# A change to a kernel

A Trainium2 kernel in Tile for eight cores. Each change is traced through the code before it is run; then its result is given, and at the end why.

## The inputs

From the reference program:

~~~python
kernel_name = 'mk_adaln_d1_jaxref_r4_e93ad5'
~~~

The reference program's inputs, by name, type and shape, before any split over the cores:

~~~text
L0_attn_x: bfloat16 [4, 1024, 256]
L0_attn_W_q: bfloat16 [256, 256]
L0_attn_b_q: bfloat16 [256]
L0_attn_W_k: bfloat16 [256, 256]
L0_attn_b_k: bfloat16 [256]
L0_attn_W_v: bfloat16 [256, 256]
L0_attn_b_v: bfloat16 [256]
L0_attn_W_o: bfloat16 [256, 256]
L0_attn_b_o: bfloat16 [256]
L0_ffn_in_proj_w: bfloat16 [768, 256]
L0_ffn_in_proj_b: bfloat16 [768]
L0_ffn_out_proj_w: bfloat16 [256, 256]
L0_ffn_out_proj_b: bfloat16 [256]
L0_ffn_ln1_g: bfloat16 [256]
L0_ffn_ln1_b: bfloat16 [256]
L0_ffn_ln2_g: bfloat16 [256]
L0_ffn_ln2_b: bfloat16 [256]
L0_ffn_wg: bfloat16 [256, 8]
L0_ffn_w1: bfloat16 [8, 256, 1024]
L0_ffn_b1: bfloat16 [8, 1024]
L0_ffn_w2: bfloat16 [8, 1024, 256]
L0_ffn_b2: bfloat16 [8, 256]
L0_c: bfloat16 [4, 256]
L0_wmod: bfloat16 [256, 1536]
~~~

## The kernel

This version passes the check below. Parts that the changes do not touch are left out, as marked.

~~~python
import numpy as np
from concourse import mybir
import concourse.bass as bass
F16 = mybir.dt.float16
BF = mybir.dt.bfloat16
F32 = mybir.dt.float32
ALU = mybir.AluOpType
ACTF = mybir.ActivationFunctionType
AX = mybir.AxisListType
LN2 = float(np.log(2.0))
def input_shard_spec():
    ab = ("core_a", "core_b")
    e8 = ("core_a", "core_b", "hbm")
    return {
        "L0_attn_x": (ab, None, None),
        "L0_attn_W_q": ("hbm", None),
        "L0_attn_W_k": ("hbm", None),
        "L0_attn_W_v": ("hbm", None),
        "L0_attn_b_q": ("hbm",),
        "L0_attn_b_k": ("hbm",),
        "L0_ffn_w1": (e8, None, None),
        "L0_ffn_w2": (e8, None, None),
# ... lines 23 to 25 left out
def _tables():
# ... lines 27 to 32 left out
    rope = np.stack([cos, sin], 1).astype(np.float16)
    import ml_dtypes
    bf = ml_dtypes.bfloat16
    I = np.eye(128, dtype=np.float32)
    PA = np.zeros((128, 128), np.float32)
    PB = np.zeros((128, 128), np.float32)
# ... lines 39 to 43 left out
    causmin = np.where(tri, 3e38, 0.0)
    m0 = np.where(np.arange(128)[None, :] > np.arange(128)[:, None], -30000.0, 0.0)
    cauneg = np.where(tri, 3e38, -30000.0)
# ... lines 47 to 52 left out
    qn = np.zeros((128, 128), np.float32)
    for q in range(4):
        for e in range(2):
            col = 32 * q + (16 if e == 0 else 0)
            rows = (rr // 16) == 2 * q + e
            kn[rows, col] = 1
            qn[rows, col] = 1.05
            qn[col, col] = 0.1
    strict = (rr[:, None] < rr[None, :]).astype(np.float32)
    rev = np.tile((8 - np.arange(8))[None, :], (128, 4)).astype(np.float32)
    c16 = np.concatenate([I, qn, kn], 1).astype(np.float16)
# ... lines 64 to 67 left out
    c32 = np.stack([1 - par, par, mE, mO, -1.0 * mE, -1.0 * mO], 1).astype(np.float32)
# ... lines 69 to 72 left out
def kernel(tc, ins, outs):
    nc = tc.nc
    out = outs[0]
    A = lambda n: ins["L0_attn_" + n]
    F = lambda n: ins["L0_ffn_" + n]
    G8 = [list(range(8))]
    rope_np, cbf_np, cbf2_np, c16_np, c16b_np, c32_np, lt_np = _tables()
    from contextlib import ExitStack
    es = ExitStack()
    with es:
        sb = es.enter_context(tc.sbuf_pool(name="sb", bufs=1))
        pp = es.enter_context(tc.sbuf_pool(name="pp", bufs=4))
        wk = es.enter_context(tc.sbuf_pool(name="wk", bufs=2))
        ps = es.enter_context(tc.psum_pool(name="ps", bufs=1))
        T = lambda shape, dt, name, tag=None: sb.tile(shape, dt, name=name, tag=tag or name)
        cnt = [0]
        BUFS = {"s": 2, "x": 2, "o": 1, "d": 1}
        def PS(shape, dt=F32, tag="x"):
            cnt[0] += 1
            return ps.tile(shape, dt, name="ps%d" % cnt[0], tag=tag, bufs=BUFS[tag])
        mm = nc.tensor.matmul
        nc.scalar.preload_act_table_set("natural_log_exp_and_others")
        xt = T([128, 8, 256], BF, "xt")
        xv = A("x").rearrange("b (s p) d -> p (b s) d", p=128)
        dma = nc.sync.dma_start
        dma(out=xt[:, 0:4], in_=xv[:, 0:4])
        pid = nc.gpsimd.partition_id()
        rowsA = T([12, 128], BF, "rowsA")
        Cc = ins["L0_c"]
        nc.gpsimd.dma_start(out=rowsA[8:10], in_=Cc.rearrange("b (c p) -> (b c) p", p=128)[bass.ds((pid // 2) * 2, 2), :])
        dma(out=rowsA[0:8], in_=Cc.rearrange("b (c p) -> (b c) p", p=128))
        cbf = T([128, cbf_np.shape[1]], BF, "cbf")
        dma(out=cbf[:], in_=nc.inline_tensor(cbf_np, name="cbf_t")[:, :])
        wmod = T([128, 2, 1536], BF, "wmod")
        wmv = ins["L0_wmod"].rearrange("(c p) o -> p c o", p=128)
        dma(out=wmod[:, :, 0:512], in_=wmv[:, :, 0:512])
        c16 = T([128, c16_np.shape[1]], F16, "c16")
        dma(out=c16[:], in_=nc.inline_tensor(c16_np, name="c16_t")[:, :])
        wqkv = T([128, 3, 256], BF, "wqkv")
        for i, n in enumerate(("W_q", "W_k", "W_v")):
            nc.gpsimd.dma_start(out=wqkv[:, i], in_=A(n)[:, :])
        nc.gpsimd.dma_start(out=rowsA[10:11], in_=A("b_q").rearrange("(c p) -> c p", p=128))
        nc.gpsimd.dma_start(out=rowsA[11:12], in_=A("b_k").rearrange("(c p) -> c p", p=128))
        c32 = T([128, 6], F32, "c32")
        dma(out=c32[:], in_=nc.inline_tensor(c32_np, name="c32_t")[:, :])
        rope = T([128, 2, 1024], F16, "rope")
        ropet = nc.inline_tensor(rope_np, name="rope_t")
        dma(out=rope[:, :, 0:512], in_=ropet[:, :, 0:512])
        cbf2 = T([128, cbf2_np.shape[1]], BF, "cbf2")
        dma(out=cbf2[:], in_=nc.inline_tensor(cbf2_np, name="cbf2_t")[:, :])
        dma(out=xt[:, 4:8], in_=xv[:, 4:8])
        dma(out=rope[:, :, 512:1024], in_=ropet[:, :, 512:1024])
        rowsB = T([32, 128], BF, "rowsB")
        rb = {}
        nrow = 0
        for n, ap, k in (("b_o", A("b_o"), 2), ("b_v", A("b_v"), 2), ("g1", F("ln1_g"), 2), ("b1n", F("ln1_b"), 2),
                         ("g2", F("ln2_g"), 2), ("b2n", F("ln2_b"), 2), ("opb", F("out_proj_b"), 2),
                         ("ipb", F("in_proj_b"), 6)):
            dma(out=rowsB[nrow:nrow + k], in_=ap.rearrange("(c p) -> c p", p=128))
            rb[n] = nrow
            nrow += k
        for n, ap, k in (("eb1", F("b1"), 8), ("eb2", F("b2"), 2)):
            dma(out=rowsB[nrow:nrow + k], in_=ap.rearrange("o (c p) -> (o c) p", p=128))
            rb[n] = nrow
            nrow += k
        w1 = T([128, 2, 1024], BF, "w1", "t4")
        dma(out=w1[:], in_=F("w1").rearrange("e (c p) f -> p (e c) f", p=128))
        w2 = T([128, 8, 256], BF, "w2")
        dma(out=w2[:], in_=F("w2").rearrange("e (c p) d -> p (e c) d", p=128))
        dma(out=wmod[:, :, 512:1536], in_=wmv[:, :, 512:1536])
        wo = T([128, 2, 256], BF, "wo")
        dma(out=wo[:], in_=A("W_o").rearrange("(c p) d -> p c d", p=128))
        ipw = T([128, 6, 256], BF, "ipw")
        dma(out=ipw[:], in_=F("in_proj_w").rearrange("(c p) d -> p c d", p=128))
        opw = T([128, 2, 256], BF, "opw")
        dma(out=opw[:], in_=F("out_proj_w").rearrange("(c p) d -> p c d", p=128))
        wg = T([128, 2, 8], BF, "wg")
        dma(out=wg[:], in_=F("wg").rearrange("(c p) e -> p c e", p=128))
# ... lines 151 to 154 left out
        dma(out=c16b[:], in_=nc.inline_tensor(c16b_np, name="c16b_t")[:, :])
        Ib = cbf[:, 0:128]
        PA, PB = cbf[:, 128:256], cbf[:, 256:384]
        causmin, cauneg, m0m, blkm = (cbf2[:, 128 * k:128 * k + 128] for k in range(4))
        I16 = c16[:, 0:128]
        qnorm, knorm = c16[:, 128:256], c16[:, 256:384]
# ... lines 161 to 167 left out
        nc.vector.memset(onesv[:, 1, 16:32], 1.0)
        ones_eo = [onesv[:, 0], onesv[:, 1]]
        epsb = T([128, 1], F32, "epsb")
        nc.gpsimd.memset(epsb[:], 1e-5)
        tiny = T([128, 1], F32, "tiny")
        nc.gpsimd.memset(tiny[:], 1e-30)
        m4 = T([128, 1], F32, "m4")
        nc.gpsimd.memset(m4[:], -4.0)
        cexp = T([128, 1], F32, "cexp")
        nc.gpsimd.memset(cexp[:], 40.0)
        mpad = T([128, 2, 128], F16, "mpad")
        nc.gpsimd.memset(mpad[:], 0.0)
        Vp = T([128, 8, 8, 32], F16, "Vp")
        nc.gpsimd.memset(Vp[:], 0.0)
        colA = PS([128, 12], BF)
        nc.tensor.transpose(colA[:], rowsA[:], Ib[0:12, 0:12])
        csb = T([128, 12], F32, "csb")
        nc.vector.tensor_copy(out=csb[:], in_=colA[:])
        bqk = T([128, 2], BF, "bqk")
        nc.vector.tensor_copy(out=bqk[:], in_=colA[:, 10:12])
        ee = T([128, 10], F32, "ee")
        na = T([128, 2, 10], F32, "na")
        nc.vector.scalar_tensor_tensor(out=na[:, 0], in0=csb[:, 0:10], scalar=-1.0, in1=csb[:, 0:10], op0=ALU.mult, op1=ALU.min)
        nc.vector.tensor_scalar(out=na[:, 1], in0=csb[:, 0:10], scalar1=0.0, scalar2=None, op0=ALU.min)
        nc.scalar.activation(out=na[:], in_=na[:], func=ACTF.Exp)
# ... lines 193 to 196 left out
        nc.vector.tensor_tensor(out=silu[:], in0=csb[:, 0:10].rearrange("p (b c) -> p c b", c=2),
                                in1=ee[:].rearrange("p (b c) -> p c b", c=2), op=ALU.mult)
        modc = T([128, 12, 5], F32, "modc")
        def mods(o0, o1):
            mp = PS([128, 12, 5])
            for o in range(o0, o1):
                for c in range(2):
                    mm(mp[:, o], lhsT=wmod[:, c, o * 128:(o + 1) * 128], rhs=silu[:, c], start=(c == 0), stop=(c == 1))
            nc.vector.tensor_copy(out=modc[:, o0:o1], in_=mp[:, o0:o1])
        mods(0, 4)
        ca1 = T([128, 2], F32, "ca1")
        nc.vector.tensor_scalar(out=ca1[:], in0=modc[:, 2:4, 4], scalar1=1.0, scalar2=None, op0=ALU.add)
        bps = PS([128, 4])
        for i in range(2):
            for j, P_ in enumerate((PA, PB)):
                mm(bps[:, 2 * i + j:2 * i + j + 1], lhsT=P_, rhs=bqk[:, i:i + 1], start=True, stop=True)
        bAB = T([128, 4], F32, "bAB")
        nc.vector.tensor_copy(out=bAB[:], in_=bps[:])
        wT = T([128, 2, 5, 128], BF, "wT")
        for c in range(2):
            wp = PS([128, 5, 128], BF)
            for k, (i, P_) in enumerate(((0, PA), (0, PB), (1, PA), (1, PB), (2, Ib))):
                nc.tensor.transpose(wp[:, k], wqkv[:, i, c * 128:(c + 1) * 128], P_)
            nc.scalar.copy(out=wT[:, c], in_=wp[:])
        def rstd_of(mv, n, tag):
            r = wk.tile([128, n], F32, name="rstd_" + tag)
            nm = wk.tile([128, n], F32, name="nmr_" + tag)
            nc.scalar.activation(out=r[:], in_=mv[:, :, 1], func=ACTF.Ln, bias=epsb[:])
            nc.scalar.activation(out=r[:], in_=r[:], func=ACTF.Exp, scale=-0.5)
            nc.vector.scalar_tensor_tensor(out=nm[:], in0=mv[:, :, 0], scalar=-1.0, in1=r[:], op0=ALU.mult, op1=ALU.mult)
            return r, nm
        QT = T([128, 1024], F16, "QT")
        KT = T([128, 1024], F16, "KT")
        KM = [T([128, 1024], F16, "KE"), T([128, 1024], F16, "KO")]
        QM = [T([128, 1024], F16, "QE"), T([128, 1024], F16, "QO")]
        hT = T([128, 2, 1024], F16, "hT", "t3")
        kmx = T([128, 2], F32, "kmx")
        nc.gpsimd.memset(kmx[:], 210.0)
        def prep(c):
            t0 = 4 * c
            st = wk.tile([128, 4, 6], F32, name="bst")
            mv = wk.tile([128, 4, 2], F32, name="bmv")
# ... lines 239 to 242 left out
            xn = wk.tile([128, 4, 256], F16, name="xn")
            for i in range(4):
                if c == 0 and i % 2:
                    nc.scalar.activation(out=xn[:, i], in_=xt[:, t0 + i], func=ACTF.Identity, scale=r[:, i:i + 1], bias=nm[:, i:i + 1])
                else:
                    nc.vector.tensor_scalar(out=xn[:, i], in0=xt[:, t0 + i], scalar1=r[:, i:i + 1], scalar2=nm[:, i:i + 1],
                                            op0=ALU.mult, op1=ALU.add)
            yield
            tp = PS([128, 2, 512], F16)
            for d in range(2):
# ... lines 253 to 255 left out
            for d in range(2):
# ... lines 257 to 259 left out
                else:
                    nc.vector.tensor_scalar(out=hT[:, d, cs], in0=tp[:, d], scalar1=ca1[:, d:d + 1],
                                            scalar2=modc[:, d, 4:5], op0=ALU.mult, op1=ALU.add)
            yield
            sq = wk.tile([128, 2, 512], BF, name="sq")
            for qk, dst in ((1, KT), (0, QT)):
                ab = wk.tile([128, 2, 512], F16, name="ab")
                for j in range(2):
                    pq = PS([128, 512])
                    for d in range(2):
                        mm(pq[:], lhsT=wT[:, d, 2 * qk + j], rhs=hT[:, d, cs], start=(d == 0), stop=(d == 1))
                    if c == 0:
                        nc.scalar.activation(out=ab[:, j], in_=pq[:], func=ACTF.Identity, bias=bAB[:, 2 * qk + j:2 * qk + j + 1])
                    else:
                        nc.vector.tensor_scalar(out=ab[:, j], in0=pq[:], scalar1=bAB[:, 2 * qk + j:2 * qk + j + 1],
                                                scalar2=None, op0=ALU.add)
                nc.vector.tensor_tensor(out=ab[:], in0=ab[:], in1=rope[:, :, cs], op=ALU.mult)
                nc.vector.tensor_tensor(out=dst[:, cs], in0=ab[:, 0], in1=ab[:, 1], op=ALU.add)
                yield
                if qk == 1:
                    nc.gpsimd.tensor_tensor(out=sq[:, 1], in0=KT[:, cs], in1=KT[:, cs], op=ALU.mult)
                    for e in range(2):
                        nc.vector.tensor_scalar(out=KM[e][:, cs], in0=KT[:, cs], scalar1=c32[:, e:e + 1], scalar2=c32[:, 2 + e:3 + e],
                                                op0=ALU.mult, op1=ALU.add)
                    kp = PS([128, 512])
                    mm(kp[:], lhsT=knorm, rhs=sq[:, 1], start=True, stop=True)
                    nc.vector.tensor_reduce(out=kmx[:, c:c + 1], in_=kp[:], axis=AX.X, op=ALU.max)
                    kmc = wk.tile([128, 1], F32, name="kmc")
                    nc.vector.tensor_scalar(out=kmc[:], in0=kmx[:, 0:1], scalar1=kmx[:, 1:2], scalar2=210.0, op0=ALU.max, op1=ALU.max)
                    yield
            u0 = 256 if c == 0 else 0
            us = slice(c * 512 + u0, (c + 1) * 512)
            (nc.vector if c == 0 else nc.gpsimd).tensor_tensor(out=sq[:, 0, u0:512], in0=QT[:, us], in1=QT[:, us], op=ALU.mult)
            qp_ = PS([128, 512])
            mm(qp_[:, u0:512], lhsT=qnorm, rhs=sq[:, 0, u0:512], start=True, stop=True)
            U = wk.tile([128, 512], F32, name="U")
            nc.scalar.activation(out=U[:, u0:512], in_=qp_[:, u0:512], func=ACTF.Ln, bias=tiny[:], scale=kmc[:])
            nc.scalar.activation(out=U[:, u0:512], in_=U[:, u0:512], func=ACTF.Exp, scale=0.5)
            for e in range(2):
                nc.vector.scalar_tensor_tensor(out=QM[e][:, us], in0=U[:, u0:512], scalar=c32[:, 4 + e:5 + e], in1=QT[:, us], op0=ALU.mult, op1=ALU.add)
            yield
            vp = PS([128, 4, 128])
            for i in range(4):
                for d in range(2):
                    mm(vp[:, i], lhsT=hT[:, d, (t0 + i) * 128:(t0 + i + 1) * 128], rhs=wT[:, d, 4], start=(d == 0), stop=(d == 1))
            vv = vp[:].rearrange("p s (j e i) -> p s j e i", e=2, i=16)
            for e in range(2):
                o_ = Vp[:, t0:t0 + 4, e::2, 16 * e:16 * e + 16]
                if c == 0:
                    nc.scalar.copy(out=o_, in_=vv[:, :, :, e])
                else:
                    nc.vector.tensor_copy(out=o_, in_=vv[:, :, :, e])
            yield
        def prep_exact():
            mt = PS([128, 2, 128], F16, "d")
            for t in range(2):
                n = 128 * (t + 1)
                md = mpad[:, t].rearrange("p (j c) -> p j c", c=16)
                for j in range(4):
                    rs = slice(32 * j, 32 * j + 32)
                    sp = PS([128, 2, n])
                    for k, e in enumerate((1, 0)):
                        mm(sp[:, k], lhsT=QT[rs, t * 128:(t + 1) * 128], rhs=KM[e][rs, 0:n], start=True, stop=False,
                           tile_position=(32 * j, 0), skip_group_check=True)
                        mm(sp[:, k, n - 128:n], lhsT=Ib, rhs=m0m, start=False, stop=True, skip_group_check=True)
                    nc.vector.tensor_reduce(out=md[:, 2 * j:2 * j + 2, 0], in_=sp[:], axis=AX.X, op=ALU.max, negate=True)
                    yield
                nc.tensor.transpose(mt[:, t], mpad[:, t], I16)
            for e in range(2):
                nc.vector.scalar_tensor_tensor(out=QM[e][:, 0:256], in0=mt[:].rearrange("p a b -> p (a b)"), scalar=c32[:, 2 + e:3 + e],
                                               in1=QT[:, 0:256], op0=ALU.mult, op1=ALU.add)
            yield
# ... lines 332 to 346 left out
        b12r = T([128, 256], F16, "b12r")
        def bc(col):
            return col.to_broadcast([128, 128])
        def side():
# ... lines 351 to 378 left out
            nc.vector.tensor_tensor(out=wsend[:, 512:514], in0=bp[:], in1=colB[:, rb["eb2"]:rb["eb2"] + 2], op=ALU.add)
            with tc.collective(replica_groups=G8, shared_outs=[wall[:]], sems=1) as cc:
                (r,) = cc.sems
                inc = cc.remote_dma_broadcast_einops(wall[:], wsend[:], remote_sem=r, repeat="R p f -> S p R f")
                cc.wait_inc(r, inc, acquire=[wall[:]])
            yield
            mods(4, 12)
            ga = T([128, 2, 4], F32, "ga")
# ... lines 387 to 456 left out
        OT = T([128, 1024], F16, "OT")
        def attention(t0, t1, fill):
            W = t1 - t0
            O = PS([128, W], F32, "o")
            D = PS([128, W], F32, "d")
            nst = t1 // 128
            pend = []
            def finish_group(g):
                st, e, Pv, w = g
                first, last = (st == 0 and e == 0), (st == nst - 1 and e == 1)
                for dst, wt in ((O, None), (D, ones_eo[e])):
                    for j in range(4):
                        mm(dst[32 * j:32 * j + 32, W - w:W], lhsT=Vp[:, st, 2 * j + e] if wt is None else wt, rhs=Pv(j),
                           start=first, stop=last, tile_position=(0, 32 * j), skip_group_check=True)
            for st in range(nst):
                w = t1 - max(t0, 128 * st)
                q0 = t1 - w
                diag = 128 * st >= t0
                both = w <= 256
                for e0 in ((0,) if both else (0, 1)):
                    es_ = (0, 1) if both else (e0,)
                    Ss = [PS([128, 2, len(es_), 512 // len(es_)], tag="s") for _ in range(2)]
                    Ps = []
                    for k in range(2):
                        for ei, e in enumerate(es_):
                            for j in (2 * k, 2 * k + 1):
                                rs = slice(32 * j, 32 * j + 32)
                                mm(Ss[k][:, j % 2, ei, 0:w], lhsT=KM[e][rs, st * 128:(st + 1) * 128], rhs=QM[e][rs, q0:q0 + w],
                                   start=True, stop=True, tile_position=(32 * j, 0))
                        P_ = pp.tile([128, 2, len(es_), w], BF, name="P")
                        sv = Ss[k][:, :, :, 0:w]
                        if diag and t0 == 0:
                            for ei in range(len(es_)):
                                nc.vector.tensor_tensor(out=sv[:, :, ei, 0:128], in0=sv[:, :, ei, 0:128],
                                                        in1=cauneg.unsqueeze(1).to_broadcast([128, 2, 128]), op=ALU.min)
                        nc.scalar.activation(out=P_[:], in_=sv, func=ACTF.Exp, scale=0.25, bias=cexp[:])
                        if diag and t0 != 0:
                            pd = P_[:, :, :, 0:128].rearrange("p a b c -> p (a b) c") if len(es_) == 1 or w == 512 else None
                            for ei in range(len(es_)):
                                pv = P_[:, :, ei, 0:128]
                                nc.vector.tensor_tensor(out=pv, in0=pv, in1=causmin.unsqueeze(1).to_broadcast([128, 2, 128]), op=ALU.min)
                        Ps.append(P_)
                    for g in pend:
                        finish_group(g)
                    pend = [(st, e, (lambda j, Ps=Ps, ei=ei: Ps[j // 2][:, j % 2, ei]), w) for ei, e in enumerate(es_)]
                    next(fill, None)
            for g in pend:
                finish_group(g)
            ld = wk.tile([128, W], F32, name="ld")
            nc.scalar.activation(out=ld[:], in_=D[:], func=ACTF.Ln, bias=tiny[:], scale=float(np.exp(-4.0)))
            nc.scalar.activation(out=ld[:], in_=ld[:], func=ACTF.Exp, scale=-1.0, bias=m4[:])
            nc.vector.tensor_tensor(out=OT[:, t0:t1], in0=O[:], in1=ld[:], op=ALU.mult)
        def chain(*gs):
            for g in gs:
                yield from g
        for _ in prep(0):
            pass
        fill = chain(prep(1), prep_exact(), side())
        attention(256, 512, fill)
        for _ in range(7):
            next(fill, None)
        attention(512, 1024, fill)
        attention(0, 256, fill)
        for _ in fill:
            pass
        OA = T([128, 8, 128], F16, "OA")
# ... lines 523 to 527 left out
        def ln_tok(src, dst, tag):
            st = wk.tile([128, 4, 6], F32, name="st2")
            mv = wk.tile([128, 4, 2], F32, name="mv2")
# ... lines 531 to 550 left out
        tp = PS([128, 2, 4, 128], F16)
# ... lines 552 to 580 left out
        vp = PS([128, 4, 256], tag="s")
# ... lines 582 to 584 left out
        nc.scalar.copy(out=v2[:], in_=vp[:])
        P2 = T([128, 2, 2, 2, 2, 128], BF, "P2", "t4")
        O2n = T([128, 2, 4, 4, 32], F16, "O2n")
        for g2 in range(2):
# ... lines 589 to 595 left out
            s2c = wk.tile([128, 8, 128], F32, name="s2c")
# ... lines 597 to 609 left out
        for hh in range(2):
            ld2 = wk.tile([128, 512], F32, name="ld2")
# ... lines 612 to 614 left out
        Y = PS([128, 4, 256], tag="s")
# ... lines 616 to 624 left out
        tp = PS([128, 2, 4, 128], F16)
# ... lines 626 to 635 left out
        y1k = T([128, 4, 256], F16, "y1k")
        nc.gpsimd.tensor_tensor(out=y1k[:], in0=y1n[:], in1=g1b[:].unsqueeze(1).to_broadcast([128, 4, 256]), op=ALU.mult)
        nc.gpsimd.tensor_tensor(out=y1k[:], in0=y1k[:], in1=b1b[:].unsqueeze(1).to_broadcast([128, 4, 256]), op=ALU.add)
        lg = PS([128, 4, 8], F32, "o")
        for l in range(4):
# ... lines 641 to 648 left out
        m2 = T([128, 4], F16, "m2")
        nc.vector.tensor_reduce(out=m2[:], in_=oh[:], axis=AX.X, op=ALU.max)
        nc.vector.tensor_tensor(out=oh[:], in0=oh[:], in1=m2[:].unsqueeze(2).to_broadcast([128, 4, 8]), op=ALU.is_equal)
        cps = PS([128, 2, 32], F32, "d")
        ohf = oh[:].rearrange("p l e -> p (l e)")
        mm(cps[:, 0], lhsT=ones16, rhs=ohf, start=True, stop=True)
        mm(cps[:, 1], lhsT=strict, rhs=ohf, start=True, stop=True)
        csb2 = T([128, 2, 32], F32, "csb2")
# ... lines 657 to 669 left out
        ohT = T([128, 512], F16, "ohT")
        nc.gpsimd.memset(ohT[:], 0.0)
        ot_ = PS([8, 4, 128], F16, "o")
        for l in range(4):
            nc.tensor.transpose(ot_[:, l], oh[:, l], I16)
        nc.vector.tensor_copy(out=ohT[0:8], in_=ot_[:].rearrange("p a b -> p (a b)"))
        ym = T([128, 8, 2, 512], F16, "ym", "big")
        Z = PS([128, 4, 256], tag="s")
# ... lines 678 to 680 left out
        for ep in range(4):
            gp = PS([128, 2, 512], tag="s")
            gsb = wk.tile([128, 2, 512], F16, name="gsb")
# ... lines 684 to 726 left out
~~~

## The check

Each version is built for the chip and then run in the instruction-level simulator with its race detector on. The run must end, and the outputs must be finite and agree with the reference within bounds. A version can fail by a data race, a semaphore race, a deadlock, NaN or inf, wrong values, a read of memory that it has not written, or a refusal by the build. The simulator fills memory that was never written with NaN and refuses most reads of bytes that still belong to an earlier tile. Tile gives a tile its slot at its first write; tiles of one tag take their slots in the order in which the code first writes them, while other ready work may be reordered; a deadlock over slots is found when the kernel is built.

## Change 1, to the kernel above

~~~diff
--- before.py
+++ after.py
@@ -56,7 +56,7 @@
             col = 32 * q + (16 if e == 0 else 0)
             rows = (rr // 16) == 2 * q + e
             kn[rows, col] = 1
-            qn[rows, col] = 1.05
+            qn[rows, col] = 1.02
             qn[col, col] = 0.1
     strict = (rr[:, None] < rr[None, :]).astype(np.float32)
     rev = np.tile((8 - np.arange(8))[None, :], (128, 4)).astype(np.float32)
@@ -86,7 +86,7 @@
         ps = es.enter_context(tc.psum_pool(name="ps", bufs=1))
         T = lambda shape, dt, name, tag=None: sb.tile(shape, dt, name=name, tag=tag or name)
         cnt = [0]
-        BUFS = {"s": 2, "x": 2, "o": 1, "d": 1}
+        BUFS = {"s": 3, "x": 1, "o": 1}
         def PS(shape, dt=F32, tag="x"):
             cnt[0] += 1
             return ps.tile(shape, dt, name="ps%d" % cnt[0], tag=tag, bufs=BUFS[tag])
@@ -96,25 +96,26 @@
         xv = A("x").rearrange("b (s p) d -> p (b s) d", p=128)
         dma = nc.sync.dma_start
         dma(out=xt[:, 0:4], in_=xv[:, 0:4])
+        rowsA = T([10, 128], BF, "rowsA")
+        rowsQ = T([2, 128], BF, "rowsQ")
+        Cc = ins["L0_c"]
+        dma(out=rowsA[0:8], in_=Cc.rearrange("b (c p) -> (b c) p", p=128))
         pid = nc.gpsimd.partition_id()
-        rowsA = T([12, 128], BF, "rowsA")
-        Cc = ins["L0_c"]
         nc.gpsimd.dma_start(out=rowsA[8:10], in_=Cc.rearrange("b (c p) -> (b c) p", p=128)[bass.ds((pid // 2) * 2, 2), :])
-        dma(out=rowsA[0:8], in_=Cc.rearrange("b (c p) -> (b c) p", p=128))
         cbf = T([128, cbf_np.shape[1]], BF, "cbf")
         dma(out=cbf[:], in_=nc.inline_tensor(cbf_np, name="cbf_t")[:, :])
         wmod = T([128, 2, 1536], BF, "wmod")
         wmv = ins["L0_wmod"].rearrange("(c p) o -> p c o", p=128)
-        dma(out=wmod[:, :, 0:512], in_=wmv[:, :, 0:512])
         c16 = T([128, c16_np.shape[1]], F16, "c16")
-        dma(out=c16[:], in_=nc.inline_tensor(c16_np, name="c16_t")[:, :])
         wqkv = T([128, 3, 256], BF, "wqkv")
         for i, n in enumerate(("W_q", "W_k", "W_v")):
-            nc.gpsimd.dma_start(out=wqkv[:, i], in_=A(n)[:, :])
-        nc.gpsimd.dma_start(out=rowsA[10:11], in_=A("b_q").rearrange("(c p) -> c p", p=128))
-        nc.gpsimd.dma_start(out=rowsA[11:12], in_=A("b_k").rearrange("(c p) -> c p", p=128))
+            dma(out=wqkv[:, i], in_=A(n)[:, :])
+        dma(out=c16[:], in_=nc.inline_tensor(c16_np, name="c16_t")[:, :])
+        dma(out=wmod[:, :, 0:512], in_=wmv[:, :, 0:512])
+        nc.gpsimd.dma_start(out=rowsQ[0:1], in_=A("b_q").rearrange("(c p) -> c p", p=128))
+        nc.gpsimd.dma_start(out=rowsQ[1:2], in_=A("b_k").rearrange("(c p) -> c p", p=128))
         c32 = T([128, 6], F32, "c32")
-        dma(out=c32[:], in_=nc.inline_tensor(c32_np, name="c32_t")[:, :])
+        nc.gpsimd.dma_start(out=c32[:], in_=nc.inline_tensor(c32_np, name="c32_t")[:, :])
         rope = T([128, 2, 1024], F16, "rope")
         ropet = nc.inline_tensor(rope_np, name="rope_t")
         dma(out=rope[:, :, 0:512], in_=ropet[:, :, 0:512])
@@ -125,20 +126,20 @@
         rowsB = T([32, 128], BF, "rowsB")
         rb = {}
         nrow = 0
+        w1 = T([128, 2, 1024], BF, "w1", "t4")
+        dma(out=w1[:], in_=F("w1").rearrange("e (c p) f -> p (e c) f", p=128))
+        w2 = T([128, 8, 256], BF, "w2")
+        dma(out=w2[:], in_=F("w2").rearrange("e (c p) d -> p (e c) d", p=128))
+        for n, ap, k in (("eb1", F("b1"), 8), ("eb2", F("b2"), 2)):
+            dma(out=rowsB[nrow:nrow + k], in_=ap.rearrange("o (c p) -> (o c) p", p=128))
+            rb[n] = nrow
+            nrow += k
         for n, ap, k in (("b_o", A("b_o"), 2), ("b_v", A("b_v"), 2), ("g1", F("ln1_g"), 2), ("b1n", F("ln1_b"), 2),
                          ("g2", F("ln2_g"), 2), ("b2n", F("ln2_b"), 2), ("opb", F("out_proj_b"), 2),
                          ("ipb", F("in_proj_b"), 6)):
             dma(out=rowsB[nrow:nrow + k], in_=ap.rearrange("(c p) -> c p", p=128))
             rb[n] = nrow
             nrow += k
-        for n, ap, k in (("eb1", F("b1"), 8), ("eb2", F("b2"), 2)):
-            dma(out=rowsB[nrow:nrow + k], in_=ap.rearrange("o (c p) -> (o c) p", p=128))
-            rb[n] = nrow
-            nrow += k
-        w1 = T([128, 2, 1024], BF, "w1", "t4")
-        dma(out=w1[:], in_=F("w1").rearrange("e (c p) f -> p (e c) f", p=128))
-        w2 = T([128, 8, 256], BF, "w2")
-        dma(out=w2[:], in_=F("w2").rearrange("e (c p) d -> p (e c) d", p=128))
         dma(out=wmod[:, :, 512:1536], in_=wmv[:, :, 512:1536])
         wo = T([128, 2, 256], BF, "wo")
         dma(out=wo[:], in_=A("W_o").rearrange("(c p) d -> p c d", p=128))
@@ -168,23 +169,21 @@
         nc.vector.memset(onesv[:, 1, 16:32], 1.0)
         ones_eo = [onesv[:, 0], onesv[:, 1]]
         epsb = T([128, 1], F32, "epsb")
-        nc.gpsimd.memset(epsb[:], 1e-5)
+        nc.vector.memset(epsb[:], 1e-5)
         tiny = T([128, 1], F32, "tiny")
-        nc.gpsimd.memset(tiny[:], 1e-30)
-        m4 = T([128, 1], F32, "m4")
-        nc.gpsimd.memset(m4[:], -4.0)
-        cexp = T([128, 1], F32, "cexp")
-        nc.gpsimd.memset(cexp[:], 40.0)
+        nc.vector.memset(tiny[:], 1e-18)
+        p37 = T([128, 1], F32, "p37")
+        nc.vector.memset(p37[:], 37.0)
+        kmx = T([128, 2], F32, "kmx")
+        nc.vector.memset(kmx[:], 510.0)
+        Vp = T([128, 8, 8, 32], F16, "Vp")
+        nc.vector.memset(Vp[:], 0.0)
         mpad = T([128, 2, 128], F16, "mpad")
-        nc.gpsimd.memset(mpad[:], 0.0)
-        Vp = T([128, 8, 8, 32], F16, "Vp")
-        nc.gpsimd.memset(Vp[:], 0.0)
-        colA = PS([128, 12], BF)
-        nc.tensor.transpose(colA[:], rowsA[:], Ib[0:12, 0:12])
-        csb = T([128, 12], F32, "csb")
+        nc.vector.memset(mpad[:], 0.0)
+        colA = PS([128, 10], BF, "o")
+        nc.tensor.transpose(colA[:], rowsA[:], Ib[0:10, 0:10])
+        csb = T([128, 10], F32, "csb")
         nc.vector.tensor_copy(out=csb[:], in_=colA[:])
-        bqk = T([128, 2], BF, "bqk")
-        nc.vector.tensor_copy(out=bqk[:], in_=colA[:, 10:12])
         ee = T([128, 10], F32, "ee")
         na = T([128, 2, 10], F32, "na")
         nc.vector.scalar_tensor_tensor(out=na[:, 0], in0=csb[:, 0:10], scalar=-1.0, in1=csb[:, 0:10], op0=ALU.mult, op1=ALU.min)
@@ -197,15 +196,19 @@
         nc.vector.tensor_tensor(out=silu[:], in0=csb[:, 0:10].rearrange("p (b c) -> p c b", c=2),
                                 in1=ee[:].rearrange("p (b c) -> p c b", c=2), op=ALU.mult)
         modc = T([128, 12, 5], F32, "modc")
-        def mods(o0, o1):
-            mp = PS([128, 12, 5])
+        def mods(o0, o1, tag):
+            mp = PS([128, 12, 5], tag=tag)
             for o in range(o0, o1):
                 for c in range(2):
                     mm(mp[:, o], lhsT=wmod[:, c, o * 128:(o + 1) * 128], rhs=silu[:, c], start=(c == 0), stop=(c == 1))
             nc.vector.tensor_copy(out=modc[:, o0:o1], in_=mp[:, o0:o1])
-        mods(0, 4)
+        mods(0, 4, "o")
         ca1 = T([128, 2], F32, "ca1")
         nc.vector.tensor_scalar(out=ca1[:], in0=modc[:, 2:4, 4], scalar1=1.0, scalar2=None, op0=ALU.add)
+        colQ = PS([128, 2], BF)
+        nc.tensor.transpose(colQ[:], rowsQ[:], Ib[0:2, 0:2])
+        bqk = T([128, 2], BF, "bqk")
+        nc.vector.tensor_copy(out=bqk[:], in_=colQ[:])
         bps = PS([128, 4])
         for i in range(2):
             for j, P_ in enumerate((PA, PB)):
@@ -214,7 +217,7 @@
         nc.vector.tensor_copy(out=bAB[:], in_=bps[:])
         wT = T([128, 2, 5, 128], BF, "wT")
         for c in range(2):
-            wp = PS([128, 5, 128], BF)
+            wp = PS([128, 5, 128], BF, "s")
             for k, (i, P_) in enumerate(((0, PA), (0, PB), (1, PA), (1, PB), (2, Ib))):
                 nc.tensor.transpose(wp[:, k], wqkv[:, i, c * 128:(c + 1) * 128], P_)
             nc.scalar.copy(out=wT[:, c], in_=wp[:])
@@ -230,8 +233,6 @@
         KM = [T([128, 1024], F16, "KE"), T([128, 1024], F16, "KO")]
         QM = [T([128, 1024], F16, "QE"), T([128, 1024], F16, "QO")]
         hT = T([128, 2, 1024], F16, "hT", "t3")
-        kmx = T([128, 2], F32, "kmx")
-        nc.gpsimd.memset(kmx[:], 210.0)
         def prep(c):
             t0 = 4 * c
             st = wk.tile([128, 4, 6], F32, name="bst")
@@ -248,7 +249,7 @@
                     nc.vector.tensor_scalar(out=xn[:, i], in0=xt[:, t0 + i], scalar1=r[:, i:i + 1], scalar2=nm[:, i:i + 1],
                                             op0=ALU.mult, op1=ALU.add)
             yield
-            tp = PS([128, 2, 512], F16)
+            tp = PS([128, 2, 512], F16, "s")
             for d in range(2):
                 for i in range(4):
                     nc.tensor.transpose(tp[:, d, i * 128:(i + 1) * 128], xn[:, i, d * 128:(d + 1) * 128], I16)
@@ -262,68 +263,85 @@
                                             scalar2=modc[:, d, 4:5], op0=ALU.mult, op1=ALU.add)
             yield
             sq = wk.tile([128, 2, 512], BF, name="sq")
+            abs_ = {}
+            u0 = 256 if c == 0 else 0
+            us = slice(c * 512 + u0, (c + 1) * 512)
             for qk, dst in ((1, KT), (0, QT)):
                 ab = wk.tile([128, 2, 512], F16, name="ab")
+                pq = PS([128, 2, 512], tag="s")
                 for j in range(2):
-                    pq = PS([128, 512])
                     for d in range(2):
-                        mm(pq[:], lhsT=wT[:, d, 2 * qk + j], rhs=hT[:, d, cs], start=(d == 0), stop=(d == 1))
+                        mm(pq[:, j], lhsT=wT[:, d, 2 * qk + j], rhs=hT[:, d, cs], start=(d == 0), stop=(d == 1))
                     if c == 0:
-                        nc.scalar.activation(out=ab[:, j], in_=pq[:], func=ACTF.Identity, bias=bAB[:, 2 * qk + j:2 * qk + j + 1])
+                        nc.scalar.activation(out=ab[:, j], in_=pq[:, j], func=ACTF.Identity, bias=bAB[:, 2 * qk + j:2 * qk + j + 1])
                     else:
-                        nc.vector.tensor_scalar(out=ab[:, j], in0=pq[:], scalar1=bAB[:, 2 * qk + j:2 * qk + j + 1],
+                        nc.vector.tensor_scalar(out=ab[:, j], in0=pq[:, j], scalar1=bAB[:, 2 * qk + j:2 * qk + j + 1],
                                                 scalar2=None, op0=ALU.add)
-                nc.vector.tensor_tensor(out=ab[:], in0=ab[:], in1=rope[:, :, cs], op=ALU.mult)
-                nc.vector.tensor_tensor(out=dst[:, cs], in0=ab[:, 0], in1=ab[:, 1], op=ALU.add)
+                    if j == 0:
+                        if qk == 1:
+                            (nc.vector if c == 0 else nc.gpsimd).tensor_tensor(out=sq[:, 1], in0=ab[:, 0], in1=ab[:, 0], op=ALU.mult)
+                        else:
+                            (nc.vector if c == 0 else nc.gpsimd).tensor_tensor(out=sq[:, 0, u0:512], in0=ab[:, 0, u0:512], in1=ab[:, 0, u0:512], op=ALU.mult)
                 yield
                 if qk == 1:
-                    nc.gpsimd.tensor_tensor(out=sq[:, 1], in0=KT[:, cs], in1=KT[:, cs], op=ALU.mult)
-                    for e in range(2):
-                        nc.vector.tensor_scalar(out=KM[e][:, cs], in0=KT[:, cs], scalar1=c32[:, e:e + 1], scalar2=c32[:, 2 + e:3 + e],
-                                                op0=ALU.mult, op1=ALU.add)
+                    nc.vector.tensor_tensor(out=ab[:], in0=ab[:], in1=rope[:, :, cs], op=ALU.mult)
+                    nc.vector.tensor_tensor(out=dst[:, cs], in0=ab[:, 0], in1=ab[:, 1], op=ALU.add)
                     kp = PS([128, 512])
                     mm(kp[:], lhsT=knorm, rhs=sq[:, 1], start=True, stop=True)
                     nc.vector.tensor_reduce(out=kmx[:, c:c + 1], in_=kp[:], axis=AX.X, op=ALU.max)
                     kmc = wk.tile([128, 1], F32, name="kmc")
-                    nc.vector.tensor_scalar(out=kmc[:], in0=kmx[:, 0:1], scalar1=kmx[:, 1:2], scalar2=210.0, op0=ALU.max, op1=ALU.max)
+                    nc.vector.tensor_scalar(out=kmc[:], in0=kmx[:, 0:1], scalar1=kmx[:, 1:2], scalar2=510.0, op0=ALU.max, op1=ALU.max)
+                    for e in range(2):
+                        nc.vector.tensor_scalar(out=KM[e][:, cs], in0=KT[:, cs], scalar1=c32[:, e:e + 1], scalar2=c32[:, 2 + e:3 + e],
+                                                op0=ALU.mult, op1=ALU.add)
                     yield
-            u0 = 256 if c == 0 else 0
-            us = slice(c * 512 + u0, (c + 1) * 512)
-            (nc.vector if c == 0 else nc.gpsimd).tensor_tensor(out=sq[:, 0, u0:512], in0=QT[:, us], in1=QT[:, us], op=ALU.mult)
-            qp_ = PS([128, 512])
-            mm(qp_[:, u0:512], lhsT=qnorm, rhs=sq[:, 0, u0:512], start=True, stop=True)
-            U = wk.tile([128, 512], F32, name="U")
-            nc.scalar.activation(out=U[:, u0:512], in_=qp_[:, u0:512], func=ACTF.Ln, bias=tiny[:], scale=kmc[:])
-            nc.scalar.activation(out=U[:, u0:512], in_=U[:, u0:512], func=ACTF.Exp, scale=0.5)
-            for e in range(2):
-                nc.vector.scalar_tensor_tensor(out=QM[e][:, us], in0=U[:, u0:512], scalar=c32[:, 4 + e:5 + e], in1=QT[:, us], op0=ALU.mult, op1=ALU.add)
-            yield
-            vp = PS([128, 4, 128])
-            for i in range(4):
-                for d in range(2):
-                    mm(vp[:, i], lhsT=hT[:, d, (t0 + i) * 128:(t0 + i + 1) * 128], rhs=wT[:, d, 4], start=(d == 0), stop=(d == 1))
-            vv = vp[:].rearrange("p s (j e i) -> p s j e i", e=2, i=16)
-            for e in range(2):
-                o_ = Vp[:, t0:t0 + 4, e::2, 16 * e:16 * e + 16]
-                if c == 0:
-                    nc.scalar.copy(out=o_, in_=vv[:, :, :, e])
                 else:
-                    nc.vector.tensor_copy(out=o_, in_=vv[:, :, :, e])
-            yield
+                    qp_ = PS([128, 512])
+                    mm(qp_[:, u0:512], lhsT=qnorm, rhs=sq[:, 0, u0:512], start=True, stop=True)
+                    U = wk.tile([128, 512], F32, name="U")
+                    nc.scalar.activation(out=U[:, u0:512], in_=qp_[:, u0:512], func=ACTF.Ln, bias=tiny[:], scale=kmc[:])
+                    nc.scalar.activation(out=U[:, u0:512], in_=U[:, u0:512], func=ACTF.Exp, scale=0.5)
+                    yield
+                    for h0 in ((256, 0) if c == 0 else (0,)):
+                        hs = slice(c * 512 + h0, c * 512 + (h0 + 256 if c == 0 else 512))
+                        h1 = h0 + 256 if c == 0 else 512
+                        nc.vector.tensor_tensor(out=ab[:, :, h0:h1], in0=ab[:, :, h0:h1], in1=rope[:, :, hs], op=ALU.mult)
+                        nc.vector.tensor_tensor(out=dst[:, hs], in0=ab[:, 0, h0:h1], in1=ab[:, 1, h0:h1], op=ALU.add)
+                        if h0 == u0:
+                            for e in range(2):
+                                nc.vector.scalar_tensor_tensor(out=QM[e][:, us], in0=U[:, u0:512], scalar=c32[:, 4 + e:5 + e], in1=QT[:, us],
+                                                               op0=ALU.mult, op1=ALU.add)
+                            yield
+                            vp = PS([128, 4, 128])
+                            for i in range(4):
+                                for d in range(2):
+                                    mm(vp[:, i], lhsT=hT[:, d, (t0 + i) * 128:(t0 + i + 1) * 128], rhs=wT[:, d, 4], start=(d == 0), stop=(d == 1))
+                            vv = vp[:].rearrange("p s (j e i) -> p s j e i", e=2, i=16)
+                            for e in range(2):
+                                o_ = Vp[:, t0:t0 + 4, e::2, 16 * e:16 * e + 16]
+                                if c == 0:
+                                    nc.scalar.copy(out=o_, in_=vv[:, :, :, e])
+                                else:
+                                    nc.vector.tensor_copy(out=o_, in_=vv[:, :, :, e])
+                            yield "v"
         def prep_exact():
-            mt = PS([128, 2, 128], F16, "d")
             for t in range(2):
                 n = 128 * (t + 1)
                 md = mpad[:, t].rearrange("p (j c) -> p j c", c=16)
-                for j in range(4):
-                    rs = slice(32 * j, 32 * j + 32)
-                    sp = PS([128, 2, n])
+                for jp in range(2):
+                    sp = PS([128, 2, 512], tag="s")
+                    sv = sp[:].rearrange("p k (e n) -> p k e n", e=2)[:, :, :, 0:n]
                     for k, e in enumerate((1, 0)):
-                        mm(sp[:, k], lhsT=QT[rs, t * 128:(t + 1) * 128], rhs=KM[e][rs, 0:n], start=True, stop=False,
-                           tile_position=(32 * j, 0), skip_group_check=True)
-                        mm(sp[:, k, n - 128:n], lhsT=Ib, rhs=m0m, start=False, stop=True, skip_group_check=True)
-                    nc.vector.tensor_reduce(out=md[:, 2 * j:2 * j + 2, 0], in_=sp[:], axis=AX.X, op=ALU.max, negate=True)
+                        for j in (2 * jp, 2 * jp + 1):
+                            rs = slice(32 * j, 32 * j + 32)
+                            mm(sv[:, j % 2, k], lhsT=QT[rs, t * 128:(t + 1) * 128], rhs=KM[e][rs, 0:n], start=True, stop=False,
+                               tile_position=(32 * j, 0), skip_group_check=True)
+                    for j in (0, 1):
+                        mm(sv[:, j, :, n - 128:n], lhsT=Ib, rhs=m0m.unsqueeze(1).to_broadcast([128, 2, 128]), start=False, stop=True, skip_group_check=True)
+                    nc.vector.tensor_reduce(out=md[:, 4 * jp:4 * jp + 4, 0], in_=sv.rearrange("p k e n -> p (k e) n") if n == 256 else sv, axis=AX.X, op=ALU.max, negate=True)
                     yield
+            mt = PS([128, 2, 128], F16)
+            for t in range(2):
                 nc.tensor.transpose(mt[:, t], mpad[:, t], I16)
             for e in range(2):
                 nc.vector.scalar_tensor_tensor(out=QM[e][:, 0:256], in0=mt[:].rearrange("p a b -> p (a b)"), scalar=c32[:, 2 + e:3 + e],
@@ -382,7 +400,7 @@
                 inc = cc.remote_dma_broadcast_einops(wall[:], wsend[:], remote_sem=r, repeat="R p f -> S p R f")
                 cc.wait_inc(r, inc, acquire=[wall[:]])
             yield
-            mods(4, 12)
+            mods(4, 12, "x")
             ga = T([128, 2, 4], F32, "ga")
             gb = T([128, 2, 4], F32, "gb")
             for g_, o in ((ga, 4), (gb, 10)):
@@ -456,66 +474,63 @@
             yield
         OT = T([128, 1024], F16, "OT")
         def attention(t0, t1, fill):
-            W = t1 - t0
-            O = PS([128, W], F32, "o")
-            D = PS([128, W], F32, "d")
+            W = 256
+            OD = PS([128, 2, W], F32, "o")
             nst = t1 // 128
-            pend = []
-            def finish_group(g):
-                st, e, Pv, w = g
-                first, last = (st == 0 and e == 0), (st == nst - 1 and e == 1)
-                for dst, wt in ((O, None), (D, ones_eo[e])):
-                    for j in range(4):
-                        mm(dst[32 * j:32 * j + 32, W - w:W], lhsT=Vp[:, st, 2 * j + e] if wt is None else wt, rhs=Pv(j),
-                           start=first, stop=last, tile_position=(0, 32 * j), skip_group_check=True)
+            pend = None
+            def finish(g):
+                st, Ps, w = g
+                for h in range(2):
+                    for e in range(2):
+                        for j in range(4):
+                            mm(OD[32 * j:32 * j + 32, h, W - w:W], lhsT=ones_eo[e] if h else Vp[:, st, 2 * j + e], rhs=Ps[j // 2][:, j % 2, e],
+                               start=(h == 0 and st == 0 and e == 0), stop=(st == nst - 1 and e == 1), tile_position=(0, 32 * j), skip_group_check=True)
             for st in range(nst):
                 w = t1 - max(t0, 128 * st)
                 q0 = t1 - w
                 diag = 128 * st >= t0
-                both = w <= 256
-                for e0 in ((0,) if both else (0, 1)):
-                    es_ = (0, 1) if both else (e0,)
-                    Ss = [PS([128, 2, len(es_), 512 // len(es_)], tag="s") for _ in range(2)]
-                    Ps = []
-                    for k in range(2):
-                        for ei, e in enumerate(es_):
-                            for j in (2 * k, 2 * k + 1):
-                                rs = slice(32 * j, 32 * j + 32)
-                                mm(Ss[k][:, j % 2, ei, 0:w], lhsT=KM[e][rs, st * 128:(st + 1) * 128], rhs=QM[e][rs, q0:q0 + w],
-                                   start=True, stop=True, tile_position=(32 * j, 0))
-                        P_ = pp.tile([128, 2, len(es_), w], BF, name="P")
-                        sv = Ss[k][:, :, :, 0:w]
-                        if diag and t0 == 0:
-                            for ei in range(len(es_)):
-                                nc.vector.tensor_tensor(out=sv[:, :, ei, 0:128], in0=sv[:, :, ei, 0:128],
-                                                        in1=cauneg.unsqueeze(1).to_broadcast([128, 2, 128]), op=ALU.min)
-                        nc.scalar.activation(out=P_[:], in_=sv, func=ACTF.Exp, scale=0.25, bias=cexp[:])
-                        if diag and t0 != 0:
-                            pd = P_[:, :, :, 0:128].rearrange("p a b c -> p (a b) c") if len(es_) == 1 or w == 512 else None
-                            for ei in range(len(es_)):
-                                pv = P_[:, :, ei, 0:128]
-                                nc.vector.tensor_tensor(out=pv, in0=pv, in1=causmin.unsqueeze(1).to_broadcast([128, 2, 128]), op=ALU.min)
-                        Ps.append(P_)
-                    for g in pend:
-                        finish_group(g)
-                    pend = [(st, e, (lambda j, Ps=Ps, ei=ei: Ps[j // 2][:, j % 2, ei]), w) for ei, e in enumerate(es_)]
+                Ps = []
+                for k in range(2):
+                    S = PS([128, 2, 2, 256], tag="s")
+                    for e in range(2):
+                        for j in (2 * k, 2 * k + 1):
+                            rs = slice(32 * j, 32 * j + 32)
+                            mm(S[:, j % 2, e, 0:w], lhsT=KM[e][rs, st * 128:(st + 1) * 128], rhs=QM[e][rs, q0:q0 + w],
+                               start=True, stop=True, tile_position=(32 * j, 0))
+                    P_ = pp.tile([128, 2, 2, w], BF, name="P")
+                    sv = S[:, :, :, 0:w]
+                    if diag and t0 == 0:
+                        dv = S[:, :, :, 0:128].rearrange("p a b c -> p (a b) c")
+                        nc.vector.tensor_tensor(out=dv, in0=dv, in1=cauneg.unsqueeze(1).to_broadcast([128, 4, 128]), op=ALU.min)
+                    nc.scalar.activation(out=P_[:].rearrange("p a b c -> p (a b) c"), in_=sv.rearrange("p a b c -> p (a b) c"), func=ACTF.Exp, scale=0.25)
+                    if diag and t0 != 0:
+                        pv = P_[:, :, :, 0:128].rearrange("p a b c -> p (a b) c")
+                        nc.vector.tensor_tensor(out=pv, in0=pv, in1=causmin.unsqueeze(1).to_broadcast([128, 4, 128]), op=ALU.min)
+                    Ps.append(P_)
                     next(fill, None)
-            for g in pend:
-                finish_group(g)
+                    if k == 0 and pend is not None:
+                        finish(pend)
+                pend = (st, Ps, w)
+            finish(pend)
             ld = wk.tile([128, W], F32, name="ld")
-            nc.scalar.activation(out=ld[:], in_=D[:], func=ACTF.Ln, bias=tiny[:], scale=float(np.exp(-4.0)))
-            nc.scalar.activation(out=ld[:], in_=ld[:], func=ACTF.Exp, scale=-1.0, bias=m4[:])
-            nc.vector.tensor_tensor(out=OT[:, t0:t1], in0=O[:], in1=ld[:], op=ALU.mult)
+            nc.scalar.activation(out=ld[:], in_=OD[:, 1], func=ACTF.Ln, bias=tiny[:], scale=float(np.exp(37.0)))
+            nc.scalar.activation(out=ld[:], in_=ld[:], func=ACTF.Exp, scale=-1.0, bias=p37[:])
+            nc.vector.tensor_tensor(out=OT[:, t0:t1], in0=OD[:, 0], in1=ld[:], op=ALU.mult)
         def chain(*gs):
             for g in gs:
                 yield from g
-        for _ in prep(0):
-            pass
-        fill = chain(prep(1), prep_exact(), side())
+        p0 = prep(0)
+        for y in p0:
+            if y == "v":
+                break
+        p1 = prep(1)
+        fill = chain(p0, p1, prep_exact(), side())
         attention(256, 512, fill)
-        for _ in range(7):
-            next(fill, None)
-        attention(512, 1024, fill)
+        for y in p1:
+            if y == "v":
+                break
+        attention(512, 768, fill)
+        attention(768, 1024, fill)
         attention(0, 256, fill)
         for _ in fill:
             pass
@@ -636,7 +651,7 @@
         y1k = T([128, 4, 256], F16, "y1k")
         nc.gpsimd.tensor_tensor(out=y1k[:], in0=y1n[:], in1=g1b[:].unsqueeze(1).to_broadcast([128, 4, 256]), op=ALU.mult)
         nc.gpsimd.tensor_tensor(out=y1k[:], in0=y1k[:], in1=b1b[:].unsqueeze(1).to_broadcast([128, 4, 256]), op=ALU.add)
-        lg = PS([128, 4, 8], F32, "o")
+        lg = PS([128, 4, 8], F32, "x")
         for l in range(4):
             for c in range(2):
                 mm(lg[:, l], lhsT=y1T[:, c, l], rhs=wg[:, c], start=(c == 0), stop=(c == 1))
@@ -649,7 +664,7 @@
         m2 = T([128, 4], F16, "m2")
         nc.vector.tensor_reduce(out=m2[:], in_=oh[:], axis=AX.X, op=ALU.max)
         nc.vector.tensor_tensor(out=oh[:], in0=oh[:], in1=m2[:].unsqueeze(2).to_broadcast([128, 4, 8]), op=ALU.is_equal)
-        cps = PS([128, 2, 32], F32, "d")
+        cps = PS([128, 2, 32], F32, "o")
         ohf = oh[:].rearrange("p l e -> p (l e)")
         mm(cps[:, 0], lhsT=ones16, rhs=ohf, start=True, stop=True)
         mm(cps[:, 1], lhsT=strict, rhs=ohf, start=True, stop=True)
@@ -669,7 +684,7 @@
         nc.vector.reciprocal(out=gate[:], in_=gs[:])
         ohT = T([128, 512], F16, "ohT")
         nc.gpsimd.memset(ohT[:], 0.0)
-        ot_ = PS([8, 4, 128], F16, "o")
+        ot_ = PS([8, 4, 128], F16, "x")
         for l in range(4):
             nc.tensor.transpose(ot_[:, l], oh[:, l], I16)
         nc.vector.tensor_copy(out=ohT[0:8], in_=ot_[:].rearrange("p a b -> p (a b)"))
~~~

### Trace

1. The hunks in order.
 - `qn` 1.05 → 1.02; `BUFS` loses "d", "s" goes to 3 slots, "x" to 1.
 - `rowsA` is split into `rowsA` [10,128] and `rowsQ` [2,128]; loads are reordered and move between queues.
 - Memsets go to VectorE; `cexp` and `m4` go, `p37` comes; `tiny` becomes 1e-18 and `kmx` 510.
 - `colA` and `mods` take tags; `wp`, `tp`, `pq` go to "s".
 - `prep` squares `ab[:, 0]` before rope, and splits QT for c=0.
 - `prep_exact` handles two j per `sp` tile of two banks.
 - `attention` uses one bank `OD` for numerator and denominator, W=256; the driver runs p0 and p1 by hand.
 - `lg`, `cps`, `ot_` change tags.

2. PSUM space. An "s" tile is at most 2·512·4 = 4096 B, two banks; 3 slots make 6. "x" is 1 bank and "o" is 1. The total is 8 banks, exactly what exists. Printed uses of "d" (`mt`, `D`, `cps`) are all converted; uses in left-out lines cannot be judged.

3. Does one "x" slot deadlock? In printed order, `colQ` is read into `bqk` before `bps` is written; `kp` is reduced before `qp_`; `qp_` is read by Ln before `vp`; `vp` is copied before the next. `mt` is consumed by the two QM operations. No printed line writes a second "x" tile before the last read of the first. The tiles inside `side` are left out.

4. New row tiles. `rowsQ[0:1]` and `rowsQ[1:2]` are both loaded, and `colQ` transposes both into [128,2]. `bqk` is copied from `colQ` and feeds `bps`. `rowsA` rows 0:8 and 8:10 cover all ten. `rowsB` counts 8+2, then 14+6, which is 30 of 32 rows, with `rb` filled from the same counter. Each byte consumed here has a writer.

5. Generators. `p0` breaks at "v" after QM[256:512] and V are emitted; the name `p0` keeps it alive. The first `next(fill)` runs h0=0, writing QT[:,0:256], and then enters p1. attention(256,512) makes 4·2 = 8 calls, and the `for y in p1` loop drains the rest, or ends at once if "v" was already delivered. The next two attention calls make 12 and 16 fill calls; `prep_exact` needs about 5, so it is emitted before attention(0,256). Columns read by each attention have been written.

6. Square before rope. `sq` reads `ab[:, 0]` before `ab` is multiplied in place. Tile orders that write after the read. A rotation preserves the head norm if PA only selects within heads; `_tables` is partly left out. A changed bound alters only a per-query shift, which softmax cancels while in range.

7. `OD` is [128,2,256] fp32, 2048 B, one bank. With st=0, h=0, e=0, each j issues `start` on quadrant j, clearing that quadrant's bits over the whole bank. w is 256 there. h=0, e=1 accumulates. h=1, e=0 has no start, finds clear bits in columns 256..511 and overwrites; e=1 accumulates. Later st add, with st=nst-1 on w=128 columns. The Trainium skill, on PSUM, permits exactly this: first_mm only on the first matmul in a bank × quadrant, with later groups on disjoint columns. This is sound.

8. Row tiles in one bank. In `attention`, `S[:, j % 2, ...]` gives each j of a pair its own 2 KiB bank, so two different row tiles never share one. The same holds for `sv[:, j % 2, k]` in `prep_exact`.

9. Now the accumulation in `prep_exact`. `sp` is [128,2,512] fp32; bank j%2 holds both k halves, k=0 at columns 0..255 and k=1 at 256..511. The loop is `for k, e in enumerate((1, 0))` with j inside, every matmul `start=True, stop=False`. By hand for t=0, jp=0, bank 0: k=0 (e=1, j=0) starts, writing columns 0..127. k=1 (e=0, j=0) starts, writing columns 256..383. Then `mm(sv[:, j, :, n-128:n], lhsT=Ib, ... start=False` writes both halves. Does the second start leave the first half's bits set? The PSUM page of the Trainium skill says first_mm clears the bits of the entire bank over the quadrants written, here all four since M=128. So half k=0 has clear bits when the mask arrives, and the mask overwrites the scores there; only half k=1 accumulates. The old code issued score then mask for k=0 before starting k=1, so it was not exposed. `skip_group_check=True` silences the group check. Bank 1 (j=1) goes the same way, as do jp=1 and t=1.

10. What the lost scores do. For e=1 and t=0 the whole 128-column block becomes 0 or -30000, so the reduced maximum is 0 for every query. For t=1, columns 0..127 keep scores, but the diagonal block contributes 0. `md` then carries a wrong negated maximum, and `QM[1][:, 0:256]` receives it. A wrong shift alone cancels in softmax, so does range matter? The new Exp has no bias, and the denominator is read as Ln(D·e^37 + 1e-18). D·e^37 overflows once D passes about e^51, and D below about e^-78 drowns in `tiny`. With a true maximum, D lies between 1 and a few hundred. Without it, D follows raw 0.25·score for the first 128 queries of odd heads, and is only partly shifted for the next 128. The exact pass exists because the Cauchy bound is too loose there, which points to large scores. Magnitudes are not printed, so the strength is inferred: wrong denominators, lost rows, possibly overflow.

11. Remaining places. The n=128 `tensor_reduce` takes [128,2,2,128] into a [128,4] output; element counts agree, and whether the builder insists on matching dimensions is not shown. `lg`, `cps` and `ot_` only move between one-bank tags. `m4` and `cexp` have no remaining printed reader.

12. Weighing. The one certain fault is the second `start=True` per bank in `prep_exact`: it erases half the scores on every schedule and raises no error. Its result should be attention rows for the first 256 queries of odd heads that are normalised out of range. Finite but wrong values are the likeliest form; inf on the way is the next, and small scores could still hide the fault.

Verdict before the run: it gives wrong values (chance of passing: 22 in 100).

### Result

The version produced NaN or inf.

~~~text
concourse.bass_interp.WorkerFailure: Worker process crashed during simulation: 1 (exit code 1), 3 (exit code 1), 4 (exit code 1), 5 (exit code 1), 6 (exit code 1), 7 (exit code 1), 8 (exit code 1)
Worker 1 raised bass_rust.NonfiniteError: dt.float32@ps84_1264_set:[[1024, 128], [1, 1024]]_acted has 3 nonfinite elements, 0.002288818359375%
(The other workers' errors are in this exception's `raised`, and on stderr.)
~~~

## Trying a fix

Step 9 found it. Worker 1's `ps84` has 1024 fp32 columns per partition, likely `attention(0, 256)`'s full-width `S` at `st` 0. Its 3 nonfinite elements, 0.0022888 % of 131072, fit Exp above about 355/4: step 10's missing shift, now overflowing directly.

~~~diff
--- before.py
+++ after.py
@@ -335,5 +335,5 @@
                         for j in (2 * jp, 2 * jp + 1):
                             rs = slice(32 * j, 32 * j + 32)
-                            mm(sv[:, j % 2, k], lhsT=QT[rs, t * 128:(t + 1) * 128], rhs=KM[e][rs, 0:n], start=True, stop=False,
+                            mm(sv[:, j % 2, k], lhsT=QT[rs, t * 128:(t + 1) * 128], rhs=KM[e][rs, 0:n], start=(k == 0), stop=False,
                                tile_position=(32 * j, 0), skip_group_check=True)
                     for j in (0, 1):
~~~

Each bank is cleared once, at `k` 0; the `k` 1 scores find clear bits in disjoint columns and overwrite, and the mask then adds to both halves. With the exact maximum, Exp stays near or below 1. No tile or slot changes. What remains is the looser 510 bound, whose small denominators may drown in `tiny`, the square before rope, and faults in lines left out that the crash hid. Chance of passing: 80 in 100.

The patched version passed the check.

The pass confirms the second `start` as the fault; the patched version was not run on a chip. The patch cures it and gives up nothing, keeping the change's two-j tiles and single mask per bank. The run does not test any other hunk alone. The forecast's "looser 510 bound" is not general: 1.02·510 exceeds 1.05·`kmx` only for `kmx` below about 495; above that, the new bound is tighter.

## Why change 1 failed

The PSUM page of the Trainium skill decides it: first_mm clears the written bits of the whole bank over the quadrants written, and a later matmul without it overwrites where a bit is clear. The earlier kernel also started twice per bank, but issued each half's mask before the next start. On a chip this does harm: the page's measured bit rule loses the same scores, so weights can overflow; not only the checker objects.

The trace in hindsight. Step 9 found the cause exactly; steps 10 and 12 chose the wrong form of failure. Step 10 says "The new Exp has no bias" and then follows only D into the Ln, "wrong denominators, lost rows, possibly overflow". It passed over the instruction met first, the Exp that writes `P_`. On the `t0 == 0` path the only other limit on its input is `cauneg`, whose unmasked value 3e38 limits nothing. Asking what bounds the Exp input would have put inf ahead of finite wrong values. The score magnitudes are not printed, so the choice was a likelihood, but the trace itself had inferred large scores.

Step 12's "erases half the scores" holds only for t=0. At t=1 the mask overwrites 128 of the 512 columns in a bank, a quarter, as step 10 implies. The patched version passed with that one line changed, so no second fault that the check can see was hidden behind the first.

To carry over. When a loop is reordered so that one accumulation group starts while another in the same PSUM bank and quadrant still has matmuls to come, check that only the first matmul there has `start` and that the groups use disjoint columns. On trn2, zeroing the region first and giving none of them `start` is sound too. If the lost sum feeds a softmax shift, check the Exp input for overflow before the denominator.
